# A two-pass recurrent attention kernel in raw Bass: GRU over 1024 steps, softmax over time, attention-gated GRU, with hand-placed semaphores on five engines

A Trainium2 kernel in raw Bass, reviewed for correctness before it was run.

## The reference

~~~python
import numpy as np
import jax
import jax.numpy as jnp
def _softmax(x, axis=-1):
    return jax.nn.softmax(x, axis=axis)
def _gelu(x):
    return jax.nn.gelu(x, approximate=True)
def _silu(x):
    return jax.nn.silu(x)
def _sigmoid(x):
    return jax.nn.sigmoid(x)
def _layernorm(x, axis=-1, eps=1e-05):
    m = jnp.mean(x, axis=axis, keepdims=True)
    v = jnp.var(x, axis=axis, keepdims=True)
    return (x - m) / jnp.sqrt(v + eps)
def _scatter_add(tgt, idx, src, axis=0):
    return tgt.at[idx].add(src)
def _segment_sum(src, seg, n):
    return jax.ops.segment_sum(src, seg, n)
kernel_name = 'mk_rec_standalone_d1_rec_r8_16dac0'
def setup_inputs(seed: int=0):
    np.random.seed(seed)
    _w = jnp.asarray
    def _rec_inputs():
        import jax
        import jax.numpy as jnp
        _rk = jax.random.key(seed)
        r_keys = 2.81802e-05 + 1.00001 * jax.random.normal(jax.random.fold_in(_rk, 1), (512, 1024, 64), jnp.float32)
        r_queries = -0.0142567 + 1.00875 * jax.random.normal(jax.random.fold_in(_rk, 2), (512, 64), jnp.float32)
        return (r_keys, r_queries)
    r_keys, r_queries = _rec_inputs()
    def _L0_rec_setup():
        import jax, jax.numpy as jnp
        import numpy as np
        U = 64
        def _gru(keys, Wx, Wh, b_in, b_rec):
            B = keys.shape[0]
            xp = jnp.einsum('bte,eu->btu', keys, Wx) + b_in
            xp = jnp.transpose(xp, (1, 0, 2))
            h0 = jnp.zeros((B, U), keys.dtype)
            def step(h, x):
                rec = h @ Wh + b_rec
                xz, xr, xh = jnp.split(x, 3, axis=-1)
                rz, rr, rh = jnp.split(rec, 3, axis=-1)
                z = jax.nn.sigmoid(xz + rz)
                r = jax.nn.sigmoid(xr + rr)
                hh = jax.nn.relu(xh + r * rh)
                h_new = z * h + (1.0 - z) * hh
                return (h_new, h_new)
            _, outs = jax.lax.scan(step, h0, xp)
            return outs
        def _agru(outputs_tbu, attn_tb, Wx, Wh, b):
            B = outputs_tbu.shape[1]
            xp = jnp.einsum('tbu,uv->tbv', outputs_tbu, Wx) + b
            h0 = jnp.zeros((B, U), outputs_tbu.dtype)
            def step(h, inp):
                x, a = inp
                rec = h @ Wh
                xr, xc = jnp.split(x, 2, axis=-1)
                rr, rc = jnp.split(rec, 2, axis=-1)
                r = jax.nn.sigmoid(xr + rr)
                c = jax.nn.relu(xc + r * rc)
                a = a[:, None]
                h_new = (1.0 - a) * h + a * c
                return (h_new, None)
            hT, _ = jax.lax.scan(step, h0, (xp, attn_tb))
            return hT
        key = jax.random.key(seed)
        ks = jax.random.split(key, 10)
        B, T, E = (256, 1024, 64)
        s_in = (2.0 / E) ** 0.5
        s_rec = (2.0 / U) ** 0.5
        return {'queries': jax.random.normal(ks[0], (B, U), jnp.float32), 'keys': jax.random.normal(ks[1], (B, T, E), jnp.float32), 'W_att': jax.random.normal(ks[2], (U, U), jnp.float32) * s_rec, 'gru_Wx': jax.random.normal(ks[3], (E, 3 * U), jnp.float32) * s_in, 'gru_Wh': jax.random.normal(ks[4], (U, 3 * U), jnp.float32) * s_rec, 'gru_b_in': jnp.zeros((3 * U,), jnp.float32), 'gru_b_rec': jnp.zeros((3 * U,), jnp.float32), 'agru_Wx': jax.random.normal(ks[5], (U, 2 * U), jnp.float32) * s_rec, 'agru_Wh': jax.random.normal(ks[6], (U, 2 * U), jnp.float32) * s_rec, 'agru_b': jnp.zeros((2 * U,), jnp.float32)}
    _L0_rec_all = _L0_rec_setup()
    _L0_rec_in = {k: v for k, v in _L0_rec_all.items() if k in ('W_att', 'gru_Wx', 'gru_Wh', 'gru_b_in', 'gru_b_rec', 'agru_Wx', 'agru_Wh', 'agru_b')}
    del _L0_rec_all
    return {'r_keys': r_keys, 'r_queries': r_queries, 'L0_rec_W_att': _L0_rec_in['W_att'], 'L0_rec_gru_Wx': _L0_rec_in['gru_Wx'], 'L0_rec_gru_Wh': _L0_rec_in['gru_Wh'], 'L0_rec_gru_b_in': _L0_rec_in['gru_b_in'], 'L0_rec_gru_b_rec': _L0_rec_in['gru_b_rec'], 'L0_rec_agru_Wx': _L0_rec_in['agru_Wx'], 'L0_rec_agru_Wh': _L0_rec_in['agru_Wh'], 'L0_rec_agru_b': _L0_rec_in['agru_b']}
def reference(r_keys, r_queries, L0_rec_W_att, L0_rec_gru_Wx, L0_rec_gru_Wh, L0_rec_gru_b_in, L0_rec_gru_b_rec, L0_rec_agru_Wx, L0_rec_agru_Wh, L0_rec_agru_b):
    import jax
    import jax.numpy as jnp
    def _L0_rec_ref(queries, keys, W_att, gru_Wx, gru_Wh, gru_b_in, gru_b_rec, agru_Wx, agru_Wh, agru_b):
        import jax, jax.numpy as jnp
        import numpy as np
        U = 64
        def _gru(keys, Wx, Wh, b_in, b_rec):
            B = keys.shape[0]
            xp = jnp.einsum('bte,eu->btu', keys, Wx) + b_in
            xp = jnp.transpose(xp, (1, 0, 2))
            h0 = jnp.zeros((B, U), keys.dtype)
            def step(h, x):
                rec = h @ Wh + b_rec
                xz, xr, xh = jnp.split(x, 3, axis=-1)
                rz, rr, rh = jnp.split(rec, 3, axis=-1)
                z = jax.nn.sigmoid(xz + rz)
                r = jax.nn.sigmoid(xr + rr)
                hh = jax.nn.relu(xh + r * rh)
                h_new = z * h + (1.0 - z) * hh
                return (h_new, h_new)
            _, outs = jax.lax.scan(step, h0, xp)
            return outs
        def _agru(outputs_tbu, attn_tb, Wx, Wh, b):
            B = outputs_tbu.shape[1]
            xp = jnp.einsum('tbu,uv->tbv', outputs_tbu, Wx) + b
            h0 = jnp.zeros((B, U), outputs_tbu.dtype)
            def step(h, inp):
                x, a = inp
                rec = h @ Wh
                xr, xc = jnp.split(x, 2, axis=-1)
                rr, rc = jnp.split(rec, 2, axis=-1)
                r = jax.nn.sigmoid(xr + rr)
                c = jax.nn.relu(xc + r * rc)
                a = a[:, None]
                h_new = (1.0 - a) * h + a * c
                return (h_new, None)
            hT, _ = jax.lax.scan(step, h0, (xp, attn_tb))
            return hT
        outs = _gru(keys, gru_Wx, gru_Wh, gru_b_in, gru_b_rec)
        qw = queries @ W_att.T
        logit = jnp.einsum('tbu,bu->bt', outs, qw)
        attn = jax.nn.softmax(logit, axis=-1)
        final = _agru(outs, attn.T, agru_Wx, agru_Wh, agru_b)
        return final
    y = _L0_rec_ref(r_queries, r_keys, L0_rec_W_att, L0_rec_gru_Wx, L0_rec_gru_Wh, L0_rec_gru_b_in, L0_rec_gru_b_rec, L0_rec_agru_Wx, L0_rec_agru_Wh, L0_rec_agru_b)
    return y
_drawn_inputs = setup_inputs
def setup_inputs(seed=0):
    import zlib
    import numpy as np
    out = dict(_drawn_inputs(seed))
    spreads = {'L0_rec_gru_b_in': (0.0, 0.1), 'L0_rec_gru_b_rec': (0.0, 0.1), 'L0_rec_agru_b': (0.0, 0.1)}
    factors = {}
    for name, (base, spread) in spreads.items():
        noise = np.random.default_rng([zlib.crc32(name.encode()), seed]).standard_normal(out[name].shape)
        drawn = base * np.exp(spread * noise) if base else spread * noise
        out[name] = jnp.asarray(drawn.astype(out[name].dtype))
    for name, factor in factors.items():
        out[name] = (out[name] * factor).astype(out[name].dtype)
    return out
~~~

## The kernel

A first version; none has passed the check yet.

The kernel runs a GRU over 1024 steps, a softmax over time of the query logits, and an attention-gated GRU whose last state is the output. Batch halves are stacked on the partitions with block-diagonal weights, and the 256 columns are split into two groups so that one group's chain fills the other's waits. Input-side matmuls are issued ahead of the recurrent ones, z products go to GpSimd and logits are gathered four steps at a time into one PSUM bank. Outputs, logits and attention pass through DRAM; semaphores are primed so that each step waits on a simple function of its index.

~~~python
from contextlib import ExitStack
import concourse.bass as bass
from concourse import mybir
F32 = mybir.dt.float32
ALU = mybir.AluOpType
ACT = mybir.ActivationFunctionType
AX_X = mybir.AxisListType.X
P = 128
CHUNK = 8
BODY = 2 * CHUNK
TILES = 4
def recurrent_attention_kernel(nc, keys_t, queries_t, w_att_t, gru_wx, gru_wh, gru_b_in, gru_b_rec,
                               agru_wx, agru_wh, agru_b, out):
    n_chunks, _, chunk_cols = keys_t.shape
    U = gru_wh.shape[0]
    COLS = chunk_cols // CHUNK
    T = n_chunks * CHUNK
    GC = COLS // 2
    GROUPS = (0, 1)
    HALVES = P // U
    TM = T // P
    BM = HALVES * COLS // P
    assert HALVES == 2 and GC == P and T % BODY == 0
    BODIES = T // BODY
    outs_dram = nc.dram_tensor("gru_outputs", (BODIES, 2, P, CHUNK, COLS), F32).ap()
    logits_dram = nc.dram_tensor("logits", (T + 1, HALVES, COLS), F32).ap()
    attn_dram = nc.dram_tensor("attention", (HALVES, T, COLS), F32).ap()
    keys = keys_t.rearrange("(k b) p (s c) -> k b p s c", b=2, s=CHUNK)
    attn_bodies = attn_dram.rearrange("h (k b s) c -> k b h s c", b=2, s=CHUNK)
    logit_bodies = logits_dram[0:T].rearrange("(k i j) h c -> k j i h c", j=TILES, i=BODY // TILES)
    with ExitStack() as ctx:
        def sb(name, shape):
            return ctx.enter_context(nc.sbuf_tensor(name, shape, F32))
        def bank(name):
            return ctx.enter_context(nc.psum_tensor(name, [P, 512], F32))
        def sem(name):
            return ctx.enter_context(nc.semaphore(name))
        def sems(name):
            return [sem(f"{name}_{'ab'[g]}") for g in GROUPS]
        weights = sb("weights", [P, 11, P])
        GX_Z, GX_R, GX_H, GH_Z, GH_R, GH_H, AX_R, AX_C, AH_R, AH_C, ATT = range(11)
        biases = sb("biases", [P, 8])
        BI, BR, BA = 0, 3, 6
        gate_bias = sb("gate_bias", [P, 3])
        q_t = sb("q_t", [P, COLS])
        qw = sb("qw", [P, COLS])
        ident = sb("ident", [P, P])
        row_sum = sb("row_sum", [P, BODY // TILES, 32])
        x = sb("x", [P, 2, CHUNK, COLS])
        h = sb("h", [P, 2, CHUNK, COLS])
        r_gate = sb("r_gate", [P, 2, GC])
        z_gate = sb("z_gate", [P, 2, GC])
        z_rest = sb("z_rest", [P, 2, GC])
        gated = sb("gated", [P, 2, GC])
        kept = sb("kept", [P, 2, GC])
        prod = sb("prod", [P, BODY, COLS])
        logit_rows = sb("logit_rows", [P, COLS])
        time_rows = sb("time_rows", [P, TM, HALVES * COLS])
        batch_rows = sb("batch_rows", [P, BM, T])
        softmax_stat = sb("softmax_stat", [P, 4, BM])
        attn = sb("attn", [P, 2, CHUNK, COLS])
        attn_rest = sb("attn_rest", [P, 2, COLS])
        state = sb("state", [P, 2, COLS])
        r_bank = [bank(f"r_bank_{'ab'[g]}") for g in GROUPS]
        z_bank = [bank(f"z_bank_{'ab'[g]}") for g in GROUPS]
        c_bank = [bank(f"c_bank_{'ab'[g]}") for g in GROUPS]
        logit_bank = bank("logit_bank")
        vec_bank = bank("vec_bank")
        w_zeroed, w_loaded, x_ready = sem("w_zeroed"), sem("w_loaded"), sem("const_ready")
        qw_summed, qw_ready, bias_ready = sem("qw_summed"), sem("qw_ready"), sem("bias_ready")
        id_zeroed, id_ready, sel_zeroed = sem("id_zeroed"), sem("id_ready"), sem("sel_zeroed")
        x_loaded = [sem("x_loaded_0"), sem("x_loaded_1")]
        x_used = sem("x_used")
        h_ready, r_summed, rh_summed, z_summed = sems("h_ready"), sems("r_summed"), sems("rh_summed"), sems("z_summed")
        r_ready, z_ready, zr_ready = sems("r_ready"), sems("z_ready"), sems("z_rest_ready")
        gated_ready, cand_ready, new_ready = sems("gated_ready"), sems("cand_ready"), sems("new_ready")
        kept_ready, prod_ready = sems("kept_ready"), sems("prod_ready")
        outs_stored = [sem("outs_stored_0"), sem("outs_stored_1")]
        logits_summed, logits_copied, logits_stored = sem("logits_summed"), sem("logits_copied"), sem("logits_stored")
        rows_loaded, turned, turned_copied = sem("rows_loaded"), sem("turned"), sem("turned_copied")
        stat_ready, exp_ready, probs_ready = sem("stat_ready"), sem("exp_ready"), sem("probs_ready")
        back, back_copied, attn_stored = sem("back"), sem("back_copied"), sem("attn_stored")
        a_loaded = [sem("a_loaded_0"), sem("a_loaded_1")]
        a_used = sems("a_used")
        s_ready, ar_summed, rc_summed = sems("s_ready"), sems("ar_summed"), sems("rc_summed")
        ar_ready, rest_ready = sems("ar_ready"), sem("rest_ready")
        agated_ready, acand_ready, anew_ready, akept_ready = (sems("agated_ready"), sems("acand_ready"),
                                                              sems("anew_ready"), sems("akept_ready"))
        out_stored = sem("out_stored")
        def gcols(g):
            return slice(g * GC, (g + 1) * GC)
        def h_at(s):
            s = s % BODY
            return h[:, s // CHUNK, s % CHUNK, :]
        def x_at(s):
            return x[:, s // CHUNK, s % CHUNK, :]
        def attn_at(s):
            return attn[:, s // CHUNK, s % CHUNK, :]
        N_WEIGHT_DMAS = 2 * 5 + 2 * 3 + 1
        N_TURN = TM * BM
        PER_COPY = 4
        N_COPY = N_TURN // PER_COPY
        block = ctx.enter_context(nc.Block())
        @block.sync
        def _(sp):
            sp.wait_ge(w_zeroed, 1)
            for half in range(HALVES):
                rows = slice(half * U, (half + 1) * U)
                for first, w in ((GX_Z, gru_wx), (GH_Z, gru_wh), (AX_R, agru_wx), (AH_R, agru_wh), (ATT, w_att_t)):
                    n = w.shape[1] // U
                    sp.dma_start(weights[rows, first:first + n, rows],
                                 w.rearrange("k (n u) -> k n u", n=n)).then_inc(w_loaded, 16)
                for first, b in ((BI, gru_b_in), (BR, gru_b_rec), (BA, agru_b)):
                    sp.dma_start(biases[rows, first:first + b.shape[1]], b).then_inc(w_loaded, 16)
            sp.dma_start(q_t[:], queries_t).then_inc(w_loaded, 16)
            def chunk_of(dram, k, b):
                return dram[k, b] if isinstance(k, int) else dram[bass.ds(k, 1), b].rearrange("a p s c -> (a p) s c")
            def load_x(dram, k, b):
                sp.dma_start(x[:, b], chunk_of(dram, k, b)).then_inc(x_loaded[b], 16)
            def store_outs(k, b):
                for g in GROUPS:
                    sp.wait_ge(h_ready[g], k * BODY + (CHUNK * (b + 1) + 1))
                sp.dma_start(chunk_of(outs_dram, k, b), h[:, b]).then_inc(outs_stored[b], 16)
            def store_logits(k):
                sp.wait_ge(logits_copied, k * BODY + BODY)
                for j in range(TILES):
                    dst = (logit_bodies[k, j] if isinstance(k, int)
                           else logit_bodies[bass.ds(k, 1), j].rearrange("a i h c -> (a i) h c"))
                    sp.dma_start(dst, logit_rows[32 * j:32 * j + 2 * BODY // TILES, :]).then_inc(logits_stored, 16)
            def load_attn(k, b):
                for half in range(HALVES):
                    src = (attn_bodies[k, b, half].rearrange("(a s) c -> a s c", a=1) if isinstance(k, int)
                           else attn_bodies[bass.ds(k, 1), b, half])
                    sp.dma_start(attn[half * U:(half + 1) * U, b],
                                 src.broadcast_to((U, CHUNK, COLS))).then_inc(a_loaded[b], 16)
            for b in range(2):
                sp.sem_inc(outs_stored[b], 16)
            sp.sem_inc(logits_stored, 16 * TILES)
            for b in range(2):
                load_x(keys, 0, b)
            with sp.Fori(0, BODIES - 1) as k:
                for b in range(2):
                    sp.wait_ge(x_used, k * BODY + CHUNK * (b + 1))
                    load_x(keys, k + 1, b)
                    store_outs(k, b)
                store_logits(k)
            for b in range(2):
                store_outs(BODIES - 1, b)
            store_logits(BODIES - 1)
            sp.wait_ge(logits_copied, T + 1)
            sp.dma_start(logits_dram[T], logit_rows[0:HALVES, :]).then_inc(logits_stored, 16)
            sp.wait_ge(logits_stored, 16 * (TILES * (BODIES + 1) + 1))
            for half in range(HALVES):
                sp.dma_start(time_rows[:, :, half * COLS:(half + 1) * COLS],
                             logits_dram[1:T + 1, half].rearrange("(m p) c -> p m c", p=P)).then_inc(rows_loaded, 16)
            for b in range(2):
                sp.wait_ge(outs_stored[b], 16 * (BODIES + 1))
            sp.wait_ge(x_used, T)
            for b in range(2):
                load_x(outs_dram, 0, b)
            sp.wait_ge(back_copied, N_COPY)
            for half in range(HALVES):
                sp.dma_start(attn_dram[half].rearrange("(m p) c -> p m c", p=P),
                             time_rows[:, :, half * COLS:(half + 1) * COLS]).then_inc(attn_stored, 16)
            sp.wait_ge(attn_stored, 16 * HALVES)
            for b in range(2):
                load_attn(0, b)
            with sp.Fori(0, BODIES - 1) as k:
                for b in range(2):
                    sp.wait_ge(x_used, k * BODY + (T + CHUNK * (b + 1)))
                    load_x(outs_dram, k + 1, b)
                    for g in GROUPS:
                        sp.wait_ge(anew_ready[g], k * BODY + (CHUNK * (b + 1) + 1))
                    sp.wait_ge(rest_ready, k * BODY + (CHUNK * (b + 1) + 1))
                    load_attn(k + 1, b)
            for g in GROUPS:
                sp.wait_ge(s_ready[g], T + 1)
            sp.dma_start(out, state[:, (T - 1) % 2, :]).then_inc(out_stored, 16)
            sp.wait_ge(out_stored, 16)
        @block.gpsimd
        def _(pool):
            nc.gpsimd.memset(ident[:], 0.0).then_inc(id_zeroed, 1)
            pool.wait_ge(id_zeroed, 1)
            nc.gpsimd.affine_select(out=ident[:], in_=ident[:], compare_op=ALU.not_equal, fill=1.0, base=0,
                                    pattern=[[-1, P]], channel_multiplier=1).then_inc(id_ready, 1)
            for g in GROUPS:
                pool.sem_inc(kept_ready[g], 1)
                pool.sem_inc(prod_ready[g], 1)
                pool.sem_inc(akept_ready[g], 1)
            pool.wait_ge(qw_ready, 1)
            def product(s, g):
                nc.gpsimd.tensor_tensor(prod[:, s, gcols(g)], h_at(s - 1)[:, gcols(g)], qw[:, gcols(g)],
                                        ALU.mult).then_inc(prod_ready[g], 1)
            with pool.Fori(0, T, BODY) as t0:
                for s in range(BODY):
                    for g in GROUPS:
                        pool.wait_ge(z_ready[g], t0 + (s + 2))
                        nc.gpsimd.tensor_tensor(kept[:, g], z_gate[:, g], h_at(s - 1)[:, gcols(g)],
                                                ALU.mult).then_inc(kept_ready[g], 1)
                        if g == 0 and s % TILES == 0:
                            pool.wait_ge(logits_summed, t0 + (s + TILES))
                        product(s, g)
            pool.wait_ge(logits_summed, T + TILES)
            for g in GROUPS:
                pool.wait_ge(h_ready[g], T + 1)
                product(0, g)
            with pool.Fori(0, T, BODY) as t0:
                for s in range(BODY):
                    for g in GROUPS:
                        if g == 0:
                            pool.wait_ge(rest_ready, t0 + (s + 2))
                        pool.wait_ge(s_ready[g], t0 + (s + 1))
                        nc.gpsimd.tensor_tensor(kept[:, g], attn_rest[:, s % 2, gcols(g)],
                                                state[:, (s - 1) % 2, gcols(g)], ALU.mult).then_inc(akept_ready[g], 1)
        @block.scalar
        def _(act):
            for g in GROUPS:
                for q in (r_ready[g], z_ready[g], zr_ready[g], ar_ready[g]):
                    act.sem_inc(q, 1)
            act.sem_inc(rest_ready, 1)
            act.wait_ge(bias_ready, 3)
            with act.Fori(0, T, BODY) as t0:
                for s in range(BODY):
                    for g in GROUPS:
                        act.wait_ge(r_summed[g], t0 + (s + 2))
                        nc.scalar.activation(r_gate[:, g], r_bank[g][:, 0:GC], ACT.Sigmoid,
                                             bias=gate_bias[:, 1:2]).then_inc(r_ready[g], 1)
                        act.wait_ge(z_summed[g], t0 + (s + 2))
                        nc.scalar.activation(z_gate[:, g], z_bank[g][:, 0:GC], ACT.Sigmoid,
                                             bias=gate_bias[:, 0:1]).then_inc(z_ready[g], 1)
                        nc.scalar.activation(z_rest[:, g], z_bank[g][:, 0:GC], ACT.Sigmoid, scale=-1.0,
                                             bias=gate_bias[:, 2:3]).then_inc(zr_ready[g], 1)
                act.wait_ge(logits_summed, t0 + 2 * BODY)
                act.wait_ge(logits_stored, t0 * TILES + 16 * TILES)
                nc.scalar.activation(logit_rows[:], logit_bank[:, 0:COLS], ACT.Copy).then_inc(logits_copied, BODY)
            act.wait_ge(logits_summed, T + BODY + 1)
            act.wait_ge(logits_stored, 16 * TILES * (T // BODY + 1))
            nc.scalar.activation(logit_rows[0:32], logit_bank[0:32, 0:COLS], ACT.Copy).then_inc(logits_copied, 1)
            act.wait_ge(stat_ready, BM + 1)
            for m in range(BM):
                nc.scalar.activation(batch_rows[:, m], batch_rows[:, m], ACT.Exp, bias=softmax_stat[:, 1, m:m + 1],
                                     accum_out=softmax_stat[:, 2, m:m + 1]).then_inc(exp_ready, 1)
            with act.Fori(0, T, BODY) as t0:
                for s in range(BODY):
                    if s % CHUNK == 0:
                        act.wait_ge(a_loaded[s // CHUNK], t0 * 2 + 32)
                    for g in GROUPS:
                        if s >= 2:
                            act.wait_ge(akept_ready[g], t0 + (s + 0))
                    nc.scalar.activation(attn_rest[:, s % 2], attn_at(s), ACT.Copy, bias=1.0,
                                         scale=-1.0).then_inc(rest_ready, 1)
                    for g in GROUPS:
                        act.wait_ge(ar_summed[g], t0 + (s + 2))
                        nc.scalar.activation(r_gate[:, g], r_bank[g][:, 0:GC], ACT.Sigmoid,
                                             bias=biases[:, BA:BA + 1]).then_inc(ar_ready[g], 1)
        @block.vector
        def _(dve):
            nc.vector.memset(weights[:], 0.0).then_inc(w_zeroed, 1)
            nc.vector.memset(row_sum[:], 0.0).then_inc(sel_zeroed, 1)
            dve.wait_ge(sel_zeroed, 1)
            for k in range(BODY // TILES):
                for half in range(HALVES):
                    nc.vector.memset(row_sum[half * U:(half + 1) * U, k, 2 * k + half:2 * k + half + 1],
                                     1.0).then_inc(x_ready, 1)
            dve.wait_ge(w_loaded, 16 * N_WEIGHT_DMAS)
            nc.vector.tensor_tensor(gate_bias[:, 0:2], biases[:, BI:BI + 2], biases[:, BR:BR + 2], ALU.add).then_inc(bias_ready, 1)
            dve.wait_ge(bias_ready, 1)
            nc.vector.tensor_scalar(gate_bias[:, 2:3], gate_bias[:, 0:1], -1.0, None, ALU.mult).then_inc(bias_ready, 1)
            dve.wait_ge(qw_summed, 1)
            nc.vector.tensor_copy(qw[:], logit_bank[:, 0:COLS]).then_inc(qw_ready, 1)
            for g in GROUPS:
                for q in (gated_ready[g], cand_ready[g], new_ready[g], agated_ready[g], acand_ready[g], anew_ready[g]):
                    dve.sem_inc(q, 1)
            for g in GROUPS:
                nc.vector.memset(h_at(-1)[:, gcols(g)], 0.0).then_inc(h_ready[g], 1)
            nc.vector.memset(state[:, 1], 0.0).then_inc(bias_ready, 1)
            with dve.Fori(0, T, BODY) as t0:
                for s in range(BODY):
                    for g in GROUPS:
                        hid, inp = c_bank[g][:, 0:GC], c_bank[g][:, GC:2 * GC]
                        cand, new = vec_bank[:, g * GC:(g + 1) * GC], vec_bank[:, (2 + g) * GC:(3 + g) * GC]
                        dve.wait_ge(rh_summed[g], t0 + (s + 2))
                        dve.wait_ge(r_ready[g], t0 + (s + 2))
                        nc.vector.scalar_tensor_tensor(gated[:, g], hid, biases[:, BR + 2:BR + 3], r_gate[:, g],
                                                       ALU.add, ALU.mult).then_inc(gated_ready[g], 1)
                        dve.wait_ge(gated_ready[g], t0 + (s + 2))
                        nc.vector.scalar_tensor_tensor(cand, inp, biases[:, BI + 2:BI + 3], gated[:, g],
                                                       ALU.add, ALU.add).then_inc(cand_ready[g], 1)
                        dve.wait_ge(cand_ready[g], t0 + (s + 2))
                        dve.wait_ge(zr_ready[g], t0 + (s + 2))
                        nc.vector.scalar_tensor_tensor(new, cand, 0.0, z_rest[:, g],
                                                       ALU.max, ALU.mult).then_inc(new_ready[g], 1)
                        if s % CHUNK == 0:
                            dve.wait_ge(outs_stored[s // CHUNK], t0 + 16)
                        dve.wait_ge(new_ready[g], t0 + (s + 2))
                        dve.wait_ge(kept_ready[g], t0 + (s + 2))
                        nc.vector.tensor_tensor(h_at(s)[:, gcols(g)], new, kept[:, g], ALU.add).then_inc(h_ready[g], 1)
            for n in range(N_COPY):
                dve.wait_ge(turned, n + 1)
                m, part = n // (TM // PER_COPY), n % (TM // PER_COPY)
                src = (r_bank + z_bank)[n % 4]
                nc.vector.tensor_copy(batch_rows[:, m, part * 512:(part + 1) * 512], src[:]).then_inc(turned_copied, 1)
            dve.wait_ge(turned_copied, N_COPY)
            for m in range(BM):
                nc.vector.reduce_max(softmax_stat[:, 0, m:m + 1], batch_rows[:, m], AX_X).then_inc(stat_ready, 1)
            dve.wait_ge(stat_ready, BM)
            nc.vector.tensor_scalar(softmax_stat[:, 1], softmax_stat[:, 0], -1.0, None, ALU.mult).then_inc(stat_ready, 1)
            dve.wait_ge(exp_ready, BM)
            nc.vector.reciprocal(softmax_stat[:, 3], softmax_stat[:, 2]).then_inc(stat_ready, 1)
            dve.wait_ge(stat_ready, BM + 2)
            for m in range(BM):
                nc.vector.tensor_scalar(batch_rows[:, m], batch_rows[:, m], softmax_stat[:, 3, m:m + 1], None,
                                        ALU.mult).then_inc(probs_ready, 1)
            for n in range(N_COPY):
                dve.wait_ge(back, n + 1)
                nc.vector.tensor_copy(time_rows[:, n, :], (r_bank + z_bank)[n % 4][:]).then_inc(back_copied, 1)
            with dve.Fori(0, T, BODY) as t0:
                for s in range(BODY):
                    for g in GROUPS:
                        hid, inp = c_bank[g][:, 0:GC], c_bank[g][:, GC:2 * GC]
                        cand, new = vec_bank[:, g * GC:(g + 1) * GC], vec_bank[:, (2 + g) * GC:(3 + g) * GC]
                        dve.wait_ge(rc_summed[g], t0 + (s + 2))
                        dve.wait_ge(ar_ready[g], t0 + (s + 2))
                        nc.vector.tensor_tensor(gated[:, g], hid, r_gate[:, g], ALU.mult).then_inc(agated_ready[g], 1)
                        dve.wait_ge(agated_ready[g], t0 + (s + 2))
                        nc.vector.scalar_tensor_tensor(cand, inp, biases[:, BA + 1:BA + 2], gated[:, g],
                                                       ALU.add, ALU.add).then_inc(acand_ready[g], 1)
                        if g == 0 and s % CHUNK == 0:
                            dve.wait_ge(a_loaded[s // CHUNK], t0 * 2 + 32)
                        dve.wait_ge(acand_ready[g], t0 + (s + 2))
                        nc.vector.scalar_tensor_tensor(new, cand, 0.0, attn_at(s)[:, gcols(g)],
                                                       ALU.max, ALU.mult).then_inc(anew_ready[g], 1)
                        dve.wait_ge(anew_ready[g], t0 + (s + 2))
                        dve.wait_ge(akept_ready[g], t0 + (s + 2))
                        nc.vector.tensor_tensor(state[:, s % 2, gcols(g)], new, kept[:, g], ALU.add).then_inc(s_ready[g], 1)
        @block.tensor
        def _(pe):
            pe.wait_ge(w_loaded, 16 * N_WEIGHT_DMAS)
            nc.tensor.matmul(logit_bank[:, 0:COLS], weights[:, ATT], q_t[:], start=True, stop=True).then_inc(qw_summed, 1)
            for g in GROUPS:
                for q in (r_summed[g], rh_summed[g], z_summed[g], ar_summed[g], rc_summed[g]):
                    pe.sem_inc(q, 1)
            pe.wait_ge(qw_ready, 1)
            pe.sem_inc(logits_summed, BODY)
            pe.wait_ge(x_ready, 2 * BODY // TILES)
            def mm(dst, w, moving, start, stop):
                return nc.tensor.matmul(dst, weights[:, w], moving, start=start, stop=stop, skip_group_check=True)
            def logit(s, last):
                j, k = s % TILES, s // TILES
                return nc.tensor.matmul(logit_bank[32 * j:32 * (j + 1), 0:COLS], row_sum[:, k], prod[:, s],
                                        start=(k == 0), stop=last, skip_group_check=True)
            with pe.Fori(0, T, BODY) as t0:
                for s in range(BODY):
                    if s > 4 and s % TILES == 1:
                        for g in GROUPS:
                            pe.wait_ge(prod_ready[g], t0 + (s - 1 + 1))
                        if s == 5:
                            pe.wait_ge(logits_copied, t0 + 0)
                        for k in range(TILES):
                            last = logit(s - 1 - TILES + k, False)
                        last.then_inc(logits_summed, TILES)
                    for g in GROUPS:
                        xs, hs = x_at(s)[:, gcols(g)], h_at(s - 1)[:, gcols(g)]
                        if g == 0 and s % CHUNK == 0:
                            pe.wait_ge(x_loaded[s // CHUNK], t0 + 16)
                        pe.wait_ge(r_ready[g], t0 + (s + 1))
                        mm(r_bank[g][:, 0:GC], GX_R, xs, True, False)
                        pe.wait_ge(zr_ready[g], t0 + (s + 1))
                        mm(z_bank[g][:, 0:GC], GX_Z, xs, True, False)
                        pe.wait_ge(cand_ready[g], t0 + (s + 1))
                        last = mm(c_bank[g][:, GC:2 * GC], GX_H, xs, True, False)
                        if g == 1 and s % CHUNK == CHUNK - 1:
                            last.then_inc(x_used, CHUNK)
                        pe.wait_ge(h_ready[g], t0 + (s + 1))
                        mm(r_bank[g][:, 0:GC], GH_R, hs, False, True).then_inc(r_summed[g], 1)
                        mm(c_bank[g][:, 0:GC], GH_H, hs, False, True).then_inc(rh_summed[g], 1)
                        mm(z_bank[g][:, 0:GC], GH_Z, hs, False, True).then_inc(z_summed[g], 1)
                for g in GROUPS:
                    pe.wait_ge(prod_ready[g], t0 + (BODY + 1))
                for k in range(TILES):
                    last = logit(BODY - TILES + k, True)
                last.then_inc(logits_summed, TILES)
            for g in GROUPS:
                pe.wait_ge(prod_ready[g], T + 2)
            pe.wait_ge(logits_copied, T)
            logit(0, True).then_inc(logits_summed, 1)
            pe.wait_ge(id_ready, 1)
            pe.wait_ge(rows_loaded, 16 * HALVES)
            for n in range(N_COPY):
                if n == 0:
                    for g in GROUPS:
                        pe.wait_ge(zr_ready[g], T + 1)
                if n >= 4:
                    pe.wait_ge(turned_copied, n - 3)
                dst = (r_bank + z_bank)[n % 4]
                for k in range(PER_COPY):
                    m, tm = n // (TM // PER_COPY), n % (TM // PER_COPY) * PER_COPY + k
                    last = nc.tensor.transpose(dst[:, k * P:(k + 1) * P], time_rows[:, tm, m * P:(m + 1) * P], ident[:])
                last.then_inc(turned, 1)
            for n in range(N_COPY):
                if n == 0:
                    pe.wait_ge(probs_ready, BM)
                if n >= 4:
                    pe.wait_ge(back_copied, n - 3)
                dst = (r_bank + z_bank)[n % 4]
                for m in range(BM):
                    last = nc.tensor.transpose(dst[:, m * P:(m + 1) * P], batch_rows[:, m, n * P:(n + 1) * P], ident[:])
                last.then_inc(back, 1)
            pe.wait_ge(back_copied, N_COPY)
            pe.wait_ge(bias_ready, 3)
            with pe.Fori(0, T, BODY) as t0:
                for s in range(BODY):
                    for g in GROUPS:
                        xs, hs = x_at(s)[:, gcols(g)], state[:, (s - 1) % 2, gcols(g)]
                        if g == 0 and s % CHUNK == 0:
                            pe.wait_ge(x_loaded[s // CHUNK], t0 + (T + 16))
                        pe.wait_ge(ar_ready[g], t0 + (s + 1))
                        mm(r_bank[g][:, 0:GC], AX_R, xs, True, False)
                        pe.wait_ge(acand_ready[g], t0 + (s + 1))
                        last = mm(c_bank[g][:, GC:2 * GC], AX_C, xs, True, False)
                        if g == 1 and s % CHUNK == CHUNK - 1:
                            last.then_inc(x_used, CHUNK)
                        pe.wait_ge(s_ready[g], t0 + (s + 1))
                        mm(r_bank[g][:, 0:GC], AH_R, hs, False, True).then_inc(ar_summed[g], 1)
                        mm(c_bank[g][:, 0:GC], AH_C, hs, False, True).then_inc(rc_summed[g], 1)
def kernel(r_keys, r_queries, L0_rec_W_att, L0_rec_gru_Wx, L0_rec_gru_Wh, L0_rec_gru_b_in, L0_rec_gru_b_rec,
           L0_rec_agru_Wx, L0_rec_agru_Wh, L0_rec_agru_b):
    import numpy as np
    import concourse.bacc as bacc
    from concourse.bass_utils import run_bass_kernel_spmd
    B, T, E = r_keys.shape
    half = B // 2
    keys = np.asarray(r_keys).reshape(2, half, T // CHUNK, CHUNK, E)
    arrays = {
        "keys_t": keys.transpose(2, 0, 4, 3, 1).reshape(T // CHUNK, 2 * E, CHUNK * half),
        "queries_t": np.asarray(r_queries).reshape(2, half, -1).transpose(0, 2, 1).reshape(-1, half),
        "w_att_t": np.asarray(L0_rec_W_att).T,
        "gru_wx": np.asarray(L0_rec_gru_Wx),
        "gru_wh": np.asarray(L0_rec_gru_Wh),
        "gru_b_in": np.asarray(L0_rec_gru_b_in).reshape(3, -1).T,
        "gru_b_rec": np.asarray(L0_rec_gru_b_rec).reshape(3, -1).T,
        "agru_wx": np.asarray(L0_rec_agru_Wx),
        "agru_wh": np.asarray(L0_rec_agru_Wh),
        "agru_b": np.asarray(L0_rec_agru_b).reshape(2, -1).T,
    }
    arrays = {k: np.ascontiguousarray(v) for k, v in arrays.items()}
    nc = bacc.Bacc("TRN2", target_bir_lowering=False, num_devices=1)
    args = [nc.dram_tensor(f"in_{k}", v.shape, F32, kind="ExternalInput").ap() for k, v in arrays.items()]
    out = nc.dram_tensor("out_state", (2 * E, half), F32, kind="ExternalOutput").ap()
    recurrent_attention_kernel(nc, *args, out)
    r = run_bass_kernel_spmd(nc, [{f"in_{k}": v for k, v in arrays.items()}], core_ids=[0])
    state = r.results[0]["out_state"]
    return np.ascontiguousarray(state.reshape(2, E, half).transpose(0, 2, 1).reshape(B, E))
~~~

## The check

The check is the build for the chip, then a run in the instruction-level simulator with its race detector on. The run must end, and the outputs must be finite and agree with the reference within bounds. The ways it can end:

A. it passes
B. a data race: two accesses to the same memory (SBUF, PSUM or DRAM) that nothing orders, a PSUM bank conflict among them
C. a semaphore race: a wait that different increments can meet, or an increment or clear that is not ordered with a wait and can change what the wait sees
D. deadlock or hang: instructions wait on each other for ever, whether the build finds the cycle, the simulator stops, or the run times out
E. NaN or inf turns up in an output or on the way
F. wrong values: finite, but they differ from the reference by more than the check allows
G. a read of memory that was never written or still holds another tile's data, or an access out of bounds
H. the build refuses the kernel: no space, an operand or instruction that the hardware rules do not allow, or a check of the builder such as low-precision accumulation
I. the chip stops the program with an error

## The review, before the run

Sizes: COLS=256, GC=128, T=1024, BODY=16, BODIES=64, TM=8, BM=4. Eight PSUM banks are used, all that exist. SBUF needs roughly 115 KiB per partition. There are 72 semaphores.

**GRU pass**
- `r_bank`, `z_bank`, `c_bank`: PE rewrites each only after `r_ready`, `zr_ready`, `cand_ready` reach `t0 + (s + 1)`, which is the reader of step s-1. All three are primed by 1. Safe.
- `c_bank` holds two products. The `GX_H` matmul with `start=True` clears the bank's written-bits, so the `GH_H` matmul with `start=False` overwrites its clear half. This matches the zero-region rule of the Trainium skill's "PSUM — Partial Sum Buffer" page.
- `vec_bank` is touched by VectorE alone, with a wait between dependent operations.
- `r_gate`, `z_gate`, `z_rest` and `kept` are reused only after `h_ready` of the step that read them, through the PE sums.
- `h_ready` is primed by the two `h_at(-1)` memsets, so PE's first `pe.wait_ge(h_ready[g], t0 + (s + 1))` passes.
- `h` ring: `dve.wait_ge(outs_stored[s // CHUNK], t0 + 16)` against a prime of 16 plus 16 per store. Safe.
- `x`: `x_used` reaches 16k+8(b+1) before each refill, and `x_loaded` is 16 per body. Safe.

**Logits**
- `logits_summed` starts at 16 and gains 4×4 per body, so ACT's `t0 + 2 * BODY` matches.
- GpSimd's `t0 + (s + TILES)` protects `prod`, and PE's `logits_copied >= t0` protects the bank.
- `logits_stored` ends at 64+64·64+16=4176, equal to SP's wait.
- Row t holds the logit of h(t-1), and rows 1..T are read back. Correct.

**Softmax**
- `turned` and `back` rotate over four banks with `n - 3` waits. Correct.
- `stat_ready` steps through 4, 5 and 6 as waited.
- DRAM reads of logits, outputs and attention each follow a full completion count.

**Attention pass**
- Primes of 1 exist for `ar_ready`, `rest_ready`, `akept_ready`, `agated_ready`, `acand_ready`, `anew_ready`, `ar_summed` and `rc_summed`.
- `s_ready` has none. Its only increment is on the state write: `nc.vector.tensor_tensor(state[:, s % 2, gcols(g)], new, kept[:, g], ALU.add).then_inc(s_ready[g], 1)`.
- The initial state is zeroed by `nc.vector.memset(state[:, 1], 0.0).then_inc(bias_ready, 1)`. That raises `bias_ready` to 3, not `s_ready`.

The first trip, t0=0, s=0, g=0:
- PE issues `AX_R` and `AX_C`, then stops at `pe.wait_ge(s_ready[g], t0 + (s + 1))`, which needs 1 and finds 0.
- VectorE waits for `rc_summed[0] >= 2`. The prime gives 1, and the second comes from PE's `AH_C` matmul behind that wait.
- ACT issues `attn_rest` for s=0, then waits for `ar_summed[0] >= 2`, which is behind the same PE wait.
- GpSimd waits for `s_ready[0] >= 1`.
- SP reaches `x_used >= T + 8` and stops, since PE never reaches s=7.

No engine can move. The end count agrees: SP finally wants `s_ready[g] >= T + 1`, while the loop gives exactly T increments per group. The author's scheme plainly assumes a prime that no engine issues.

**Other doubts**
- `store_logits` sends an `[8, 256]` source to a `[4, 2, 256]` destination. Element order agrees, and the builder must accept differently split sides.
- `"a p s c -> (a p) s c"` merges a size-1 dimension.
- ACT skips the `akept_ready` wait for s=0 and s=1 of later bodies. Its earlier `ar_summed` waits already imply those reads are done.
- Weight layout, bias order, the negated z bias and `1 - a` through Copy agree with the reference.

The place that deserves least trust is the start of the attention loop, at `s_ready`. The GRU pass and softmax should finish, then everything stops.

A 2%, B 3%, C 2%, D 86%, E 1%, F 1%, G 1%, H 4%, I 0%

Forecast: D.

## The result

The version deadlocked.

~~~text
DeadlockException: Deadlock detected!
simulate(): machine quiescent with 34 timeline(s) still parked — deadlock:
  core 0 I-1374: parked on SemWait { wait: SyncWait { sync_type: semaphore, id: 158, ant_name: Some("rc_summed_a"), wait_mode: sem_ge_reg, wait_value: None, wait_reg: Some("DVE_tmp_1371") }, receive_overhead_ns: 11 }
  core 0 I-2234: parked on DeviceAcquire { device: Engine { engine: PE, component: WAIT_STAGE }, role: OTHER, parts: DeviceParts { mask: 65535, mode: 0 } }
  core 0 I-2234: parked on SemWait { wait: SyncWait { sync_type: semaphore, id: 154, ant_name: Some("s_ready_a"), wait_mode: sem_ge_reg, wait_value: None, wait_reg: Some("PE_tmp_2227") }, receive_overhead_ns: 29 }
  core 0 I-2235: parked on DeviceAcquire { device: Engine { engine: PE, component: WAIT_STAGE }, role: OTHER, parts: DeviceParts { mask: 65535, mode: 0 } }
  core 0 I-2237: parked on DeviceAcquire { device: Engine { engine: PE, component: WAIT_STAGE }, role: OTHER, parts: DeviceParts { mask: 65535, mode: 0 } }
  core 0 I-2239: parked on DeviceAcquire { device: Engine { engine: PE, component: WAIT_STAGE }, role: OTHER, parts: DeviceParts { mask: 65535, mode: 0 } }
  core 0 I-2241: parked on DeviceAcquire { device: Engine { engine: PE, component: WAIT_STAGE }, role: OTHER, parts: DeviceParts { mask: 65535, mode: 0 } }
  core 0 I-2242: parked on DeviceAcquire { device: Engine { engine: PE, component: WAIT_STAGE }, role: OTHER, parts: DeviceParts { mask: 65535, mode: 0 } }
  core 0 I-2244: parked on DeviceAcquire { device: Engine { engine: PE, component: WAIT_STAGE }, role: OTHER, parts: DeviceParts { mask: 65535, mode: 0 } }
  core 0 I-2512: parked on SemWait { wait: SyncWait { sync_type: semaphore, id: 111, ant_name: Some("x_used"), wait_mode: sem_ge_reg, wait_value: None, wait_reg: Some("SP_tmp_177") }, receive_overhead_ns: 0 }
  core 0 I-400: parked on SemWait { wait: SyncWait { sync_type: semaphore, id: 154, ant_name: Some("s_ready_a"), wait_mode: sem_ge_reg, wait_value: None, wait_reg: Some("Pool_tmp_397") }, receive_overhead_ns: 35 }
  core 0 I-402: parked on DeviceAcquire { device: Engine { engine: Pool, component: WAIT_STAGE }, role: OTHER, parts: DeviceParts { mask: 65535, mode: 0 } }
  core 0 I-404: parked on DeviceAcquire { device: Engine { engine: Pool, component: WAIT_STAGE }, role: OTHER, parts: DeviceParts { mask: 65535, mode: 0 } }
  core 0 I-752: parked on SemWait { wait: SyncWait { sync_type: semaphore, id: 156, ant_name: Some("ar_summed_a"), wait_mode: sem_ge_reg, wait_value: None, wait_reg: Some("Activation_tmp_749") }, receive_overhead_ns: 8 }
[cut]
~~~

## The repair

A later version passed the same check. Against the failing version:

~~~diff
--- before.py
+++ after.py
@@ -218,7 +218,7 @@
                 for q in (r_ready[g], z_ready[g], zr_ready[g], ar_ready[g]):
                     act.sem_inc(q, 1)
             act.sem_inc(rest_ready, 1)
-            act.wait_ge(bias_ready, 3)
+            act.wait_ge(bias_ready, 2)
             with act.Fori(0, T, BODY) as t0:
                 for s in range(BODY):
                     for g in GROUPS:
@@ -273,7 +273,7 @@
                     dve.sem_inc(q, 1)
             for g in GROUPS:
                 nc.vector.memset(h_at(-1)[:, gcols(g)], 0.0).then_inc(h_ready[g], 1)
-            nc.vector.memset(state[:, 1], 0.0).then_inc(bias_ready, 1)
+                nc.vector.memset(state[:, 1, gcols(g)], 0.0).then_inc(s_ready[g], 1)
             with dve.Fori(0, T, BODY) as t0:
                 for s in range(BODY):
                     for g in GROUPS:
@@ -407,7 +407,6 @@
                     last = nc.tensor.transpose(dst[:, m * P:(m + 1) * P], batch_rows[:, m, n * P:(n + 1) * P], ident[:])
                 last.then_inc(back, 1)
             pe.wait_ge(back_copied, N_COPY)
-            pe.wait_ge(bias_ready, 3)
             with pe.Fori(0, T, BODY) as t0:
                 for s in range(BODY):
                     for g in GROUPS:
~~~

## Which parts matter

Each of these was run through the same check:

- only the part of the repair at lines 221 to 221 (from `act.wait_ge(bias_ready, 3)`) of the failing version: deadlocked, as before
- only the part of the repair at lines 276 to 276 (from `nc.vector.memset(state[:, 1], 0.0).then_inc(bias_ready, 1)`) of the failing version: deadlocked, as before
- only the part of the repair at lines 410 to 410 (from `pe.wait_ge(bias_ready, 3)`) of the failing version: deadlocked, as before
- the repair without its part at lines 221 to 221 (from `act.wait_ge(bias_ready, 3)`) of the failing version: deadlocked, as before
- the repair without its part at lines 276 to 276 (from `nc.vector.memset(state[:, 1], 0.0).then_inc(bias_ready, 1)`) of the failing version: deadlocked, as before
- the repair without its part at lines 410 to 410 (from `pe.wait_ge(bias_ready, 3)`) of the failing version: deadlocked, as before

## Why

The fault is a missing initial count on `s_ready`. In the attention loop PE waits with `pe.wait_ge(s_ready[g], t0 + (s + 1))` and GpSimd with `pool.wait_ge(s_ready[g], t0 + (s + 1))`. At t0 = 0, s = 0 both need 1, and that count must stand for the zeroed starting state.

The starting state is written by `nc.vector.memset(state[:, 1], 0.0).then_inc(bias_ready, 1)`, which counts on `bias_ready`. No priming loop touches `s_ready` either. Its only increment in the failing version is on the last VectorE instruction of a step, `nc.vector.tensor_tensor(state[:, s % 2, gcols(g)], new, kept[:, g], ALU.add).then_inc(s_ready[g], 1)`.

In PE's code the wait on `s_ready` stands before the matmuls that increment `ar_summed` and `rc_summed`. In VectorE's code the wait on `rc_summed` opens the step, and the `s_ready` increment closes it.

On the first trip, s = 0, g = 0:
- PE needs `s_ready_a` at 1 and finds 0. Its `AH_R` and `AH_C` matmuls stay behind that wait.
- VectorE needs `rc_summed_a` at 2. PE's prime gives 1, and the second count is behind PE's wait.
- ACT has issued `attn_rest` and needs `ar_summed_a` at 2, which is behind the same wait.
- GpSimd needs `s_ready_a` at 1.
- SP needs `x_used` at T + 8. In this loop PE first raises it at s = 7.

PE waits for VectorE and VectorE waits for PE, while the other three wait on them. The tool prints these same waits: `s_ready_a` for PE and Pool registers, `rc_summed_a` for a DVE register, `ar_summed_a` for an Activation register and `x_used` for an SP register. The PE and Pool entries on `DeviceAcquire` are parked on the engine's `WAIT_STAGE`, which fits work queued behind the blocked wait; one of them bears the blocked PE instruction's own id, I-2234.

The repair makes the zeroing memset carry the count, once per group: `nc.vector.memset(state[:, 1, gcols(g)], 0.0).then_inc(s_ready[g], 1)`. `s_ready` now starts at 1 and ends at T + 1, which is what SP's final `sp.wait_ge(s_ready[g], T + 1)` needs. This is a cure: the count comes from the write the readers depend on, so PE and GpSimd cannot read `state` before it is zeroed.

Moving the increment leaves `bias_ready` with only two counts, both from the `gate_bias` instructions. ACT's `act.wait_ge(bias_ready, 3)` must therefore go or be lowered (the repair makes it 2), or ACT never enters the GRU loop. PE's `pe.wait_ge(bias_ready, 3)` must go or be lowered too, or PE stops before the attention loop. The deleted PE line ordered the state memset before PE's reads, and `s_ready` now does that.

The runs bear this out. Each part alone deadlocked, and the repair without any one part deadlocked, so all three are needed together. The ACT and PE edits do not remove the original fault; they follow from moving the increment. Messages of the partial runs are not printed, so where each one stopped is inferred from the counts.

A shorter repair may be to keep the `bias_ready` lines and prime `s_ready` with a `sem_inc` on VectorE; not run. Such an increment does not itself show that the memset has completed. Register values are not printed, so the first-trip placement rests on the arithmetic above.

## On a chip

The same code should hang a chip too, since no instruction that can still run supplies the count that PE and GpSimd wait for; this rests on the code. The Trainium skill's "Debugging Trainium Hangs" page lists unsatisfiable semaphore waits among the causes of a kernel hang and says an execute that outlives the timeout returns `NRT_TIMEOUT` or status 1204; no chip run is shown.

## The review in hindsight

The review was right in both letter and cause. The deciding step was to list the primes of the attention pass semaphore by semaphore, note of `s_ready` that it "has none", and see that the state memset raised `bias_ready` instead.

It then walked the first trip on all five engines. The five waits it predicted (`s_ready`, `rc_summed`, `ar_summed`, `s_ready` on GpSimd, `x_used` on SP) are the semaphore waits in the part of the tool's message that is shown. Checking the end count, T increments against a final wait for T + 1, gave a second, independent sign.

It does not tie its 14% for the other letters to particular points; the other doubts it lists, such as the `store_logits` shapes and the skipped `akept_ready` waits at s = 0 and 1, concern code the passing repair leaves unchanged. No real flaw stands out.

## What to carry to other kernels

Where loops wait on a linear function of the step index, list every semaphore with its initial count and check the first trip and the last wait against it; one missing prime can stop every engine that depends on it. Let the instruction that writes the initial value carry the count its readers wait for. When an increment moves from one semaphore to another, recount every wait on both: in the runs above, moving the increment without changing both waits for 3 on the old semaphore still deadlocked.
